# A change to a kernel

A Trainium2 kernel in raw Bass. Each change is traced through the code before it is run; then its result is given, and at the end why.

## The inputs

From the reference program:

~~~python
kernel_name = 'mk_hybrid_d1_jaxref_r8_379b2b'
~~~

The reference program's inputs, by name, type and shape:

~~~text
L0_attn_a_x: float32 [4, 512, 128]
L0_attn_a_Wq: float32 [128, 128]
L0_attn_a_Wk: float32 [128, 128]
L0_attn_a_Wv: float32 [128, 128]
L0_attn_a_Wo: float32 [128, 128]
L0_attn_a_bo: float32 [128]
L0_attn_b_A: float32 [256, 16]
L0_attn_b_Bm: float32 [256, 16]
L0_attn_b_Cm: float32 [16, 256]
L0_attn_b_Dv: float32 [256]
L0_attn_b_W_dt: float32 [256, 1]
L0_attn_b_conv_w: float32 [256, 1, 3]
L0_attn_b_W_in: float32 [512, 128]
L0_attn_b_W_out: float32 [128, 256]
L0_ffn_Wg: float32 [8, 128]
L0_ffn_bg: float32 [8]
L0_ffn_bias: float32 [8]
L0_ffn_W1: float32 [8, 512, 128]
L0_ffn_b1: float32 [8, 512]
L0_ffn_W2: float32 [8, 128, 512]
L0_ffn_b2: float32 [8, 128]
L0_ffn_Ws1: float32 [512, 128]
L0_ffn_bs1: float32 [512]
L0_ffn_Ws2: float32 [128, 512]
L0_ffn_bs2: float32 [128]
~~~

## The kernel

This version passes the check below. Parts that the changes do not touch are left out, as marked.

~~~python
from contextlib import ExitStack
import numpy as np
import concourse.bass as bass
from concourse import mybir
ALU = mybir.AluOpType
ACT = mybir.ActivationFunctionType
AX = mybir.AxisListType
F32 = mybir.dt.float32
F16 = mybir.dt.float16
I32 = mybir.dt.int32
BF16 = mybir.dt.bfloat16
P = 128
D = 128
B = 4
L = 512
TT = L // P
# ... lines 17 to 19 left out
MAX_AT = 6 * HD
E = 8
X = E + 1
F = 512
C = F // P
# ... lines 25 to 30 left out
FFNS = 2
# ... lines 32 to 45 left out
PRODUCTS = [(0, 0), (1, 0), (0, 1)]
# ... lines 47 to 56 left out
    order = [("xn", 0), ("qk", 0), ("v", 0), ("kT", 0, 0), ("qT", 0, 0), ("kT", 0, 1), ("qT", 0, 1)]
# ... lines 58 to 60 left out
        after = n + 1 < PAIRS
# ... lines 62 to 75 left out
            order += {0: [("xn", a + 1)], 1: [("qk", a + 1), ("v", a + 1)],
                      5: [("kT", a + 1, 0), ("qT", a + 1, 0)], 6: [("kT", a + 1, 1), ("qT", a + 1, 1)]}.get(p, [])
    return order + [("w", QUADS - 1), ("at", B - 1), ("wo", B - 1)]
TURN = {unit: i for i, unit in enumerate(ring_order())}
# ... lines 80 to 94 stand in the diff
ROW_AT = S_AT + NT
BASE_AT = ROW_AT + NT
ONES_AT = BASE_AT + E
# ... lines 98 to 105 stand in the diff
BANKS = 8
def bank_order():
    order = []
    def of_shared(r, b):
        return [("su", r, b, c) for c in range(C)]
# ... lines 111 to 155 left out
        ring = ring_of(unit)
# ... lines 157 to 161 left out
HOMES = homes()
def bank_of(unit):
    return HOMES[unit][0]
def count_of(unit):
    return HOMES[unit][1]
def hybrid_block_kernel(nc, x_in, wqkv_in, wo_in, bo_in, w1_in, b1_in, w2_in, b2_in, wg_in, gate_rows_in,
                        a_in, bm_in, cm_in, dv_in, wdt_in, conv_in, win_in, win_rows_in, wout_in, b1e_in, grids_in,
                        counts_in,
                        cos_in, sin_in, fold_in, ident_dram, neg_eye_in, mask_qk_in, mask_kq_in, out):
    with ExitStack() as ctx:
        def sb(name, shape, dt=F32):
            return ctx.enter_context(nc.sbuf_tensor(name, shape, dt))
        def sem(name):
            return ctx.enter_context(nc.semaphore(name))
        ps = ctx.enter_context(nc.psum_tensor("ps", [P, 8, 512], F32))
# ... lines 177 to 179 left out
        w1 = sb("w1", [P, 2, X, F], F16)
        b1 = sb("b1", [P, X * C])
        w2 = sb("w2", [P, 2, X, C, D], F16)
        b2 = sb("b2", [X, D])
# ... lines 184 to 201 left out
        wa = sb("wa", [N, 1])
        x_all = sb("x_all", [P, B, TT, D])
        bias_rows = sb("bias_rows", [P, P], BF16)
        grids = sb("grids", [P, GRIDS])
        counts = sb("counts", [P, 2, P], BF16)
        ident_f16 = sb("ident_f16", [P, P], F16)
        stats = sb("stats", [P, TT, 6])
        mean_sum = sb("mean_sum", [P, TT])
        mean_dif = sb("mean_dif", [P, TT])
        sq_sum = sb("sq_sum", [P, TT])
        mean = sb("mean", [P, NORMS, TT])
        spacer = sb("spacer", [P, 1])
# ... lines 214 to 242 left out
        route = sb("route", [P, TT, X])
# ... lines 244 to 248 left out
        idx = sb("idx", [P, FFNS, B, TT, 2], I32)
        of_row = sb("of_row", [P, TT, 2, E])
        wts_raw = sb("wts_raw", [P, TT, 2])
        wts = sb("wts", [P, FFNS, B, TT, 2])
# ... lines 253 to 259 stand in the diff
        w2_raw = arena[:, X * F:2 * X * F].rearrange("p (e c d) -> p e c d", e=X, c=C)
        tops_part = sb("tops_part", [P, 2 * PIECES])
        tops = sb("tops", [P, 4])
# ... lines 263 to 271 left out
        def part(t, at, shape, dt=F32):
            size = int(np.prod(shape)) * (1 if dt == F32 else 2) // (1 if dt == F32 else 4)
# ... lines 274 to 277 left out
        tile_row, weight_row, tile_expert = (weighed[:, NT * i:NT * (i + 1)].bitcast(I32) for i in range(4, 7))
        which = part(weighed, 7 * NT, [NT, C], BF16)
        expert_of, tiles_past, first_row, list_end = (weighed[:, NT * i:NT * (i + 1)] for i in range(4))
# ... lines 281 to 283 left out
        xrow4 = part(probs_words, 0, [B, TT, ROW], F16)
        xrow4_words = probs_words[:, 0:B * TT * ROW // 2].rearrange("p (a t w) -> p a t w", a=B, t=TT)
# ... lines 286 to 288 left out
        xrow = part(probs_words, 3584, [2, TT, ROW], F16)
        xrow_words = probs_words[:, 3584:3584 + TT * ROW].rearrange("p (a t w) -> p a t w", a=2, t=TT)
# ... lines 291 to 301 left out
        y_t = part(arena, 8064, [YT, D])
        xcv = part(probs_words, 0, [2, 2, L])
        hid16_t = part(probs_words, 2048, [HT, 2, F], F16)
# ... lines 305 to 324 left out
        xg_words = qk_words[:, 0:XG * ROW // 2].rearrange("p (a w) -> p a w", a=XG)
        over = part(v_words, 1536, [E, TILES_OF])
        past = part(v_words, 1536 + E * TILES_OF, [NT, E])
        rows_dram = [nc.dram_tensor(f"rows_dram{r}", [ROWS, ROW // 2], I32, kind="Internal") for r in range(FFNS)]
        weights_dram = nc.dram_tensor("weights_dram", [X * P, WROW], F16, kind="Internal")
        y_dram = nc.dram_tensor("y_dram", [RESULTS, D], F32, kind="Internal")
# ... lines 331 to 361 left out
        bank_free = [sem(f"bank_free{i}") for i in range(BANKS)]
        late_in = sem("late_in")
        goes_to_ready = sem("goes_to_ready")
        scale_rows_ready = sem("scale_rows_ready")
# ... lines 366 to 372 stand in the diff
        x16_ready = sem("x16_ready")
        sel_ready = sem("sel_ready")
        route_ready = sem("route_ready")
        idx_ready = sem("idx_ready")
        scattered = [sem(f"scattered{b}") for b in range(B)]
        map_ready = sem("map_ready")
        bias_ready = sem("bias_ready")
        own_high_ready = sem("own_high_ready")
        own_low_ready = sem("own_low_ready")
        xg_loaded = [sem(f"xg_loaded{i}") for i in range(XG)]
        high_t_ready = sem("high_t_ready")
        low_t_ready = sem("low_t_ready")
        y_stored = [sem(f"y_stored{i}") for i in range(YT)]
# ... lines 386 to 401 left out
        out_stored = sem("out_stored")
        x_dram = x_in.rearrange("b (t p) d -> b p t d", p=P)
        out_dram = out.rearrange("b (t p) d -> b p t d", p=P)
        attn_loads = [(wqkv, wqkv_in), (cos, cos_in), (sin, sin_in), (fold, fold_in), (neg_eye, neg_eye_in), (mask_qk, mask_qk_in),
                      (mask_kq, mask_kq_in), (wo, wo_in), (bo, bo_in)]
        ffn_loads = [(wg, wg_in), (gate_rows, gate_rows_in), (w1_raw, w1_in),
                     (b1, b1_in), (w2_raw, w2_in), (b2, b2_in), (grids, grids_in), (counts, counts_in)]
        scan_loads = [(a_mat, a_in), (bm, bm_in), (cm, cm_in), (wdt, wdt_in), (conv, conv_in),
                      ]
        def xf_of(r, b):
            return xf4[:, b] if r == 0 else xf[:, b % 2]
        def x16T_of(r, b):
            return x16T4[:, b] if r == 0 else x16T[:, b % 2]
# ... lines 415 to 442 left out
        def _(sp):
            sp.dma_start(x_all[:, 0], x_dram[0]).then_inc(x_loaded[0], 16)
            sp.dma_start(ident[:], ident_dram).then_inc(ident_in, 16)
            for dst, src in attn_loads:
                sp.dma_start(whole(dst), src).then_inc(consts_in, 16)
            sp.dma_start(x_all[:, 1], x_dram[1]).then_inc(x_loaded[1], 16)
            for dst, src in ffn_loads:
                sp.dma_start(whole(dst), src).then_inc(ffn_in, 16)
            for b in (2, 3):
                sp.dma_start(x_all[:, b], x_dram[b]).then_inc(x_loaded[b], 16)
            for dst, src in scan_loads:
                sp.dma_start(whole(dst), src).then_inc(scan_in, 16)
            sp.wait_ge(ffn_in, 16 * len(ffn_loads))
            fill = grids[:, FILL_AT:FILL_AT + ROW].bitcast(I32)
            for r in range(FFNS):
                sp.dma_start(rows_dram[r].ap().rearrange("(n p k) d -> p n (k d)", p=P, k=2),
                             fill.unsqueeze(1).broadcast_to([P, ROWS // (2 * P), ROW])).then_inc(zeroed, 16)
            of_parts = weights_dram.ap().rearrange("(x p) (w f) -> p w x f", p=P, w=2)
            sp.wait_ge(low_ready, PIECES)
            for w in range(2):
                sp.dma_start(of_parts[:, w], w1[:, w]).then_inc(weights_stored, 16)
            sp.wait_ge(roped, B)
            sp.dma_start(win, win_in).then_inc(late_in, 16)
            sp.dma_start(win_rows, win_rows_in).then_inc(late_in, 16)
            sp.dma_start(wout, wout_in).then_inc(late_in, 16)
            sp.dma_start(b1e, b1e_in).then_inc(late_in, 16)
            sp.dma_start(dv_rows, dv_in).then_inc(late_in, 16)
            def tiles(r):
                weights_at, rows_at = [], []
# ... lines 472 to 485 stand in the diff
                    if n >= XG:
# ... lines 487 to 505 stand in the diff
                for m in range(B * TT):
                    sp.dma_start(yg[:, m // TT, m % TT], y_dram.ap()[SPARE + 2 * P * m:SPARE + 2 * P * (m + 1), :].rearrange("(p k) d -> p k d", k=2)
                                 ).then_inc(gathered[m], 16)
            tiles(0)
            tiles(1)
            for m in range(B * TT):
                sp.wait_ge(combined, NEAR * TT + m + 1)
                sp.dma_start(out_dram[m // TT][:, m % TT], x_all[:, m // TT, m % TT]).then_inc(out_stored, 16)
            sp.wait_ge(out_stored, 16 * B * TT)
        @block.gpsimd
        def _(pool):
# ... lines 517 to 520 left out
            nc.gpsimd.memset(bias_rows[:].bitcast(I32), 0)
# ... lines 522 to 524 left out
            nc.gpsimd.memset(q_tok[:].bitcast(I32), 0)
            nc.gpsimd.memset(k_tok[:].bitcast(I32), 0).then_inc(pads_set, 1)
# ... lines 527 to 537 left out
            def add_bias(a):
                pool.wait_ge(xna_ready, (a + 1) * TT)
                nc.gpsimd.tensor_tensor(x_all[:, a], x_all[:, a], bo[:].unsqueeze(1).broadcast_to([P, TT, D]),
                                        ALU.add).then_inc(bias_added, 1)
# ... lines 542 to 607 left out
            def combine(b):
# ... lines 609 to 613 left out
                nc.gpsimd.tensor_tensor(x_all[:, b], x_all[:, b], yg[:, b, :, 0, :], ALU.add).then_inc(far_combined, 1)
            def residual(b):
                pool.wait_ge(xsf_ready, TT * (b + 1))
                nc.gpsimd.tensor_tensor(x_all[:, b], x_all[:, b], xsf[:, b], ALU.add).then_inc(residual_ready, 1)
            def bias_table():
                pool.wait_ge(scales_ready, 1)
                pool.wait_ge(late_in, 80)
                rows = slice(0, BIAS_ROWS)
# ... lines 622 to 631 left out
                link(nc.gpsimd.tensor_scalar(scaled, high, grids[rows, PART_AT:PART_AT + 1], None, ALU.mult))
                nc.gpsimd.tensor_tensor(bias_rows[rows, :], rest, scaled, ALU.add).then_inc(bias_ready, 1)
# ... lines 634 to 643 left out
            def scatter(r, b):
# ... lines 645 to 647 left out
                for t in range(TT):
                    for k in range(2):
                        nc.gpsimd.indirect_dma_start(rows_dram[r].ap(), bass.IndirectOffsetOnAxis(ap=idx[:, r, b, t, k:k + 1], axis=0),
                                                     xrow_words_of(r, b)[:, t, :].bitcast(I32), None).then_inc(scattered[b], 16)
            def tiles(r):
                def store(s):
                    n = r * NT + s
                    pool.wait_ge(goes_to_ready, n + 1)
                    pool.wait_ge(bank_free[bank_of(("dn", r, s))], count_of(("dn", r, s)))
                    nc.gpsimd.indirect_dma_start(y_dram.ap(), bass.IndirectOffsetOnAxis(ap=goes_to[:, n % YT:n % YT + 1], axis=0),
                                                 y_t[:, n % YT, :], None).then_inc(y_stored[n % YT], 16)
                for s in range(NT):
                    store(s)
            for b in range(B - 1):
                next_root()
            for b in range(B - 1):
                split_rows(0, b)
            bias_table()
            pool.wait_ge(zeroed, 32)
            next_root()
            scatter(0, 0)
            split_rows(0, 3)
            for b in range(1, B):
                scatter(0, b)
            tiles(0)
            scan_norm, last_norm = 2 * B, 3 * B
# ... lines 674 to 695 left out
            tiles(1)
        @block.scalar
        def _(act):
# ... lines 699 to 735 left out
            def take_high_weights(k, piece):
                raw, parts, scale = ((w1_raw, w1, up_scale), (w2_raw, w2, down_scale))[k]
# ... lines 738 to 769 left out
            def scan_constants():
                of = take2(("wa",))
                nc.scalar.copy(wa[:], ps[0:N, of, 0:1]).then_inc(bank_free[of], 1)
                of = take2(("sw",))
                nc.scalar.copy(step_w[:], ps[:, of, 0:STEP_AT + N]).then_inc(bank_free[of], 1)
            def tokens_T(b):
# ... lines 776 to 778 left out
                nc.scalar.copy(xnT2[:, b % 2, :], ps[:, of, :]).then_inc(bank_free[of], 1)
            def tokens_T_high(b):
# ... lines 781 to 786 left out
                nc.scalar.copy(x16T[:, b % 2, 0, :], ps[:, of, :]).then_inc(bank_free[of], 1)
# ... lines 788 to 800 left out
            def gates(r, b):
# ... lines 802 to 805 left out
                nc.scalar.activation(score[:, b, :, 0:E], ps[:, of, 0:TT * E].rearrange("p (t e) -> p t e", t=TT),
                                     ACT.Sigmoid, scale=1.0 / X_SCALE).then_inc(bank_free[of], 1)
            def shared_hidden(r, b, of_c=range(C)):
                g = r * B + b
                for c in of_c:
                    of = take2(("su", r, b, c))
                    if c == 0 and g >= 1:
                        act.wait_ge(own_low_ready, 2 * g)
                    nc.scalar.activation(hid[:, c, :], ps[:, of, :], ACT.Gelu, bias=b1[:, E * C + c:E * C + c + 1],
                                         scale=up_back[:]).then_inc(bank_free[of], 1)
                    if c % 2 == 1:
                        act.wait_ge(bank_free[of], count_of(("su", r, b, c)))
                        act.wait_ge(bank_free[bank_of(("su", r, b, c - 1))], count_of(("su", r, b, c - 1)))
# ... lines 819 to 826 left out
            def shared_back(r, b):
# ... lines 828 to 832 left out
                nc.scalar.activation(ownT, ps[:, of, :], ACT.Identity, scale=down_back[:]).then_inc(bank_free[of], 1)
            def route_T(r, b):
# ... lines 835 to 839 left out
                nc.scalar.copy(routeT_of(r, b), ps[0:X, of, :]).then_inc(bank_free[of], 1)
            def tiles(r):
                for s in range(NT):
                    n = r * NT + s
                    of = take2(("up", r, s))
                    if n >= HT:
                        act.wait_ge(low_t_ready, n - HT + 1)
                    nc.scalar.activation(hid_t[:, n % HT, :], ps[:, of, :], ACT.Gelu, scale=up_back[:]).then_inc(bank_free[of], 1)
                    act.wait_ge(bank_free[of], count_of(("up", r, s)))
                    if n >= HT:
                        before = ("dn", (n - HT) // NT, (n - HT) % NT)
                        act.wait_ge(bank_full[bank_of(before)], count_of(before))
                    nc.scalar.activation(hid16_t[:, n % HT, 0, :], hid_t[:, n % HT, :], ACT.Identity,
                                         scale=hid_scale[:]).then_inc(high_t_ready, 1)
            def scan_first(b):
                of = take2(("sx", b))
                nc.scalar.copy(xsT[:, b, :], ps[:, of, :]).then_inc(bank_free[of], 1)
# ... lines 857 to 868 left out
            def scan_gates(b):
                for c in (1, 0):
# ... lines 871 to 873 left out
                    if b >= 1:
                        before = ("y", b - 1, c)
                        act.wait_ge(bank_free[bank_of(before)], count_of(before))
# ... lines 877 to 949 left out
        def _(pe):
# ... lines 951 to 989 left out
            def scores(n, u):
# ... lines 991 to 996 left out
                for t in MAX_UNITS[u]:
                    keys = P * (t + 1)
                    for h in range(2):
                        rows = slice(W2 * h, W2 * h + MAX_AT)
                        pe.matmul(ps[:, to + h, o:o + keys], q1T[rows, a % 2, p, t * P:(t + 1) * P],
                                  kT[rows, a % 2, p, 0:keys], start=True, stop=False)
                    for r in range(2):
                        for h in range(2):
                            rows = slice(W2 * h, W2 * h + W2)
# ... lines 1006 to 1013 left out
            def scores_T(n, u):
# ... lines 1015 to 1019 left out
                for j in PROB_UNITS[u]:
                    size = L - P * j
                    for h in range(2):
                        rows = slice(W2 * h, W2 * h + MAX_AT + 2)
                        pe.matmul(ps[:, to + h, o:o + size], kT[rows, a % 2, p, j * P:(j + 1) * P],
                                  q2T[rows, n % 2, j * P:L], start=True, stop=False)
                    for r in range(2):
                        for h in range(2):
                            rows = slice(W2 * h, W2 * h + W2)
# ... lines 1029 to 1116 left out
            def give2(unit):
                assert AT[unit] == given[0], unit
                given[0] += 1
                if count_of(unit) > 1:
                    pe.wait_ge(bank_free[bank_of(unit)], count_of(unit) - 1)
                return bank_of(unit)
            def read2(unit):
                pe.wait_ge(bank_free[bank_of(unit)], count_of(unit))
            def full(unit, mm):
                mm.then_inc(bank_full[bank_of(unit)], 1)
            def stay_awake(to, products):
                for _ in range(products):
                    pe.matmul(ps[:, to, :], ident_f16[:], w1[:, 0, 0, :], start=True, stop=True, skip_group_check=True)
# ... lines 1130 to 1183 left out
            def route_T(r, b):
                to = give2(("rt", r, b))
                pe.wait_ge(route_ready, r * B + b + 1)
                for t in range(TT):
                    mm = pe.transpose(ps[0:X, to, t * P:(t + 1) * P], route[:, t, :], ident[:])
                full(("rt", r, b), mm)
            def shared_down(r, b):
                g = r * B + b
                to = give2(("sd", r, b))
                stay_awake(to, 3)
                for c in range(C):
                    if c % 2 == 0:
                        pe.wait_ge(own_low_ready, g * 2 + c // 2 + 1)
                    for k, (w, v) in enumerate(PRODUCTS):
                        mm = pe.matmul(ps[:, to, :], w2[:, w, E, c, :], hid16_of(b)[:, v, c, :], start=(c == 0 and k == 0),
                                       stop=(c == C - 1 and k == 2))
                full(("sd", r, b), mm)
            def own_outputs(r, b):
                to = give2(("ba", r, b))
                read2(("rt", r, b))
                for t in range(TT):
                    pe.matmul(ps[:, to, t * D:(t + 1) * D], routeT_of(r, b)[:, t * P:(t + 1) * P], b2[:], start=(t == 0), stop=False,
                              skip_group_check=True)
                read2(("sd", r, b))
                for t in range(TT):
                    mm = pe.matmul(ps[:, to, t * D:(t + 1) * D], ownT[:, t * P:(t + 1) * P], ident[:], start=False, stop=True,
                                   skip_group_check=True)
# ... lines 1211 to 1227 stand in the diff
                    pe.wait_ge(xg_loaded[n % XG], 16 * (n // XG + 1))
                    half = ps[:, to, 0:P].bitcast(F16)
                    for v in range(2):
                        mm = pe.transpose(half[:, v * P:(v + 1) * P], xg[:, n % XG, v * D:(v + 1) * D], ident_f16[:])
                    full(("tr", r, s), mm)
                def up(s):
                    n = r * NT + s
                    to = give2(("up", r, s))
                    pe.matmul(ps[:, to, :], bias_rows[0:BIAS_ROWS, :], which[0:BIAS_ROWS, s, :].unsqueeze(2).broadcast_to([BIAS_ROWS, C, P]),
                              start=True, stop=False, skip_group_check=True)
                    pe.wait_ge(wt_loaded[s % WT], 16 * (r * len(range(s % WT, NT, WT)) + s // WT + 1))
                    read2(("tr", r, s))
                    for c in range(C):
                        for w, v in PRODUCTS:
                            mm = pe.matmul(ps[:, to, c * P:(c + 1) * P], w1t[:, s % WT, w, c * P:(c + 1) * P], xgT[:, n % GT, v, :], start=False, stop=(v == 1), skip_group_check=True)
# ... lines 1243 to 1258 stand in the diff
                        turn(k)
                    if 1 <= k <= NT:
                        up(k - 1)
                    if k >= LAG:
                        down(k - LAG)
            def scan_first(b):
                to = give2(("sx", b))
                if b == 0:
                    for q in range(3):
                        stay_awake(to, 6)
                        pe.wait_ge(y_stored[(NT - 3 + q) % YT], 16 * len(range((NT - 3 + q) % YT, NT, YT)))
                    stay_awake(to, 6)
                    pe.wait_ge(gathered[0], 16)
                    stay_awake(to, 4)
                    for t in range(TT):
                        pe.wait_ge(combined, t + 1)
                        stay_awake(to, 2)
                    for ready in (var_ready, rstd_ready):
                        pe.wait_ge(ready, 2 * B + 1)
                        stay_awake(to, 3)
# ... lines 1279 to 1282 left out
            def scan_step(b):
                to = give2(("dt", b))
                stay_awake(to, 2)
# ... lines 1286 to 1303 left out
            def scan_outputs(b):
                pe.wait_ge(state_ready, b + 1)
                for c in range(2):
                    mm = pe.matmul(ps[:, bank_of(("y", b, c)), :], cm[:, c * P:(c + 1) * P], state[:, b % 2, :], start=False, stop=True,
                                   skip_group_check=True)
                    full(("y", b, c), mm)
            def scan_project_back(b):
                to = give2(("mo", b))
                stay_awake(to, 3)
                for c in (1, 0):
                    read2(("y", b, c))
                    for t in range(TT):
                        mm = pe.matmul(ps[:, to, t * D:(t + 1) * D], z_of(b)[:, c, t * P:(t + 1) * P], wout[:, c, :],
                                       start=(c == 1 and t == 0), stop=(c == 0), skip_group_check=True)
# ... lines 1318 to 1340 left out
            choice(1)
            tokens_T(0, 3)
            gates(0, 3)
# ... lines 1344 to 1356 stand in the diff
            scan_conv(0)
            scan_direct(0)
            scan_first(1)
# ... lines 1360 to 1404 left out
            ranks(1, 3)
            shared_up(1, 3, second_half)
            own_outputs(1, 2)
# ... lines 1408 to 1414 stand in the diff
                def __init__(self, semaphore):
                    self.semaphore, self.n = semaphore, 0
                def __call__(self, ins):
# ... lines 1418 to 1427 left out
            def norm_stats(src, link, scale=1.0, of_tiles=False, minus=False):
# ... lines 1429 to 1435 left out
                nc.vector.tensor_tensor(mean_sum[:], mean_e, mean_o, ALU.add)
                nc.vector.tensor_tensor(mean_dif[:], mean_e, mean_o, ALU.subtract)
                link(nc.vector.scalar_tensor_tensor(sq_sum[:], sq_e, D * EPS, sq_o, ALU.add, ALU.add))
                nc.vector.tensor_scalar(mean[:, at], mean_sum[:], -0.5 if minus else 0.5, None, ALU.mult)
                link(nc.vector.scalar_tensor_tensor(mean_dif[:], mean_dif[:], 0.25 / scale ** 2, mean_dif[:], ALU.mult, ALU.mult))
                nc.vector.scalar_tensor_tensor(var_eps[:, at], sq_sum[:], 1.0 / (D * scale ** 2), mean_dif[:], ALU.mult,
                                               ALU.add).then_inc(var_ready, 1)
# ... lines 1443 to 1516 left out
            def attention_post(a):
                of = take(("wo", a))
                dve.wait_ge(bias_added, a + 1)
                nc.vector.tensor_tensor(x_all[:, a].rearrange("p t d -> p (t d)"), ps[:, of, :],
                                        x_all[:, a].rearrange("p t d -> p (t d)"),
                                        ALU.add).then_inc(slot_free[slot_of(("wo", a))], 1)
# ... lines 1523 to 1538 left out
            def take_low_weights(k, piece):
                raw, parts, scale = ((w1_raw, w1, up_scale), (w2_raw, w2, down_scale))[k]
# ... lines 1541 to 1622 left out
            def tokens_split(b):
                dve.wait_ge(bank_free[bank_of(("gx", 0, b))], count_of(("gx", 0, b)))
# ... lines 1625 to 1627 left out
            def tokens_low(b):
                dve.wait_ge(bank_free[bank_of(("gx", 1, b))], count_of(("gx", 1, b)))
                nc.vector.tensor_tensor(x16T[:, b % 2, 1, :], xnT2[:, b % 2, :], x16T[:, b % 2, 0, :], ALU.subtract).then_inc(x16_ready, 1)
            def choose(r, b):
                g = r * B + b
                sc = score[:, b]
                dve.wait_ge(bank_free[bank_of(("gg", r, b))], count_of(("gg", r, b)))
# ... lines 1635 to 1646 left out
                nc.vector.tensor_scalar(sel[:], left[:, :, 0:E], -1.5, None, ALU.is_lt).then_inc(sel_ready, 1)
# ... lines 1648 to 1650 left out
            def place(r, b):
# ... lines 1652 to 1658 left out
                nc.vector.tensor_tensor(filled_rows[:], earlier[:, TT], filled_rows[:], ALU.add).then_inc(bank_free[of], 1)
# ... lines 1660 to 1674 left out
            def map_tiles(r):
                dve.wait_ge(bank_free[bank_of(("gr", r, B - 1))], count_of(("gr", r, B - 1)))
                post_link(nc.vector.tensor_tensor(n_of[:], filled_rows[:], grids[:, BASE_AT:BASE_AT + E], ALU.subtract))
                post_link(nc.vector.tensor_tensor(over[:], n_of[:].unsqueeze(2).broadcast_to([P, E, TILES_OF]),
                                                  grids[:, 0:TILES_OF].unsqueeze(1).broadcast_to([P, E, TILES_OF]), ALU.is_gt))
                post_link(nc.vector.tensor_reduce(tiles_of[:], over[:], AX.X, ALU.add))
                post_link(nc.vector.tensor_tensor_scan(tiles_to[:], grids[:, ONES_AT:ONES_AT + E], tiles_of[:], 0.0, ALU.mult, ALU.add))
                post_link(nc.vector.tensor_tensor(past[:], tiles_to[:].unsqueeze(1).broadcast_to([P, NT, E]),
                                                  grids[:, S_AT:S_AT + NT].unsqueeze(2).broadcast_to([P, NT, E]), ALU.is_le))
                post_link(nc.vector.tensor_reduce(expert_of[:], past[:], AX.X, ALU.add))
                post_link(nc.vector.tensor_tensor(past[:], past[:], tiles_of[:].unsqueeze(1).broadcast_to([P, NT, E]), ALU.mult))
                post_link(nc.vector.tensor_reduce(tiles_past[:], past[:], AX.X, ALU.add))
                post_link(nc.vector.scalar_tensor_tensor(first_row[:], expert_of[:], float(B * L), grids[:, ROW_AT:ROW_AT + NT],
                                                         ALU.mult, ALU.add))
                post_link(nc.vector.scalar_tensor_tensor(first_row[:], tiles_past[:], -float(P), first_row[:], ALU.mult, ALU.add))
                nc.vector.tensor_scalar(list_end[:], expert_of[:], float(B * L), float(B * L), ALU.mult, ALU.add)
                for c in range(C):
                    nc.vector.tensor_scalar(which[:, :, c], expert_of[:], grids[:, MOD_AT + c:MOD_AT + c + 1], None, ALU.is_equal)
                nc.vector.tensor_copy(tile_expert[:], expert_of[:])
                nc.vector.tensor_scalar(weight_row[:], expert_of[:], float(P), None, ALU.mult)
                nc.vector.tensor_copy(tile_row[:], first_row[:]).then_inc(map_ready, 1)
            def shared_low(r, b):
                g = r * B + b
                for half in range(2):
                    two = slice(2 * half, 2 * half + 2)
                    dve.wait_ge(own_high_ready, g * 2 + half + 1)
                    nc.vector.scalar_tensor_tensor(hid16_of(b)[:, 1, two], hid[:, two], hid_scale[:], hid16_of(b)[:, 0, two], ALU.mult,
                                                   ALU.subtract).then_inc(own_low_ready, 1)
            def shared_add(r, b):
                x_flat = x_all[:, b].rearrange("p t d -> p (t d)")
                of = take2(("ba", r, b))
                nc.vector.tensor_tensor(x_flat, ps[:, of, :], x_flat, ALU.add).then_inc(bank_free[of], 1)
                dve.wait_ge(bank_free[of], count_of(("ba", r, b)))
            def tiles(r):
# ... lines 1709 to 1727 stand in the diff
                    nc.vector.scalar_tensor_tensor(hid16_t[:, n % HT, 1, :], hid_t[:, n % HT, :], hid_scale[:],
                                                   hid16_t[:, n % HT, 0, :], ALU.mult, ALU.subtract).then_inc(low_t_ready, 1)
                def results(s):
                    n = r * NT + s
# ... lines 1732 to 1738 stand in the diff
                    if 1 <= k - 1 <= NT:
                        low(k - 2)
                    if k >= LAG:
                        results(k - LAG)
            def combine(r, b):
                x = x_all[:, b]
                for s in range(TT + 2):
                    m = (r * NEAR + b) * TT + s
                    if s < TT:
                        dve.wait_ge(gathered[b * TT + s], 16 * (r + 1))
                        nc.vector.scalar_tensor_tensor(x[:, s, :], yg[:, b, s, 0, :], wts[:, r, b, s, 0:1], x[:, s, :],
                                                       ALU.mult, ALU.add).then_inc(first_added, 1)
                    if 1 <= s <= TT:
                        dve.wait_ge(first_added, m)
                        nc.vector.scalar_tensor_tensor(x[:, s - 1, :], yg[:, b, s - 1, 1, :], wts[:, r, b, s - 1, 1:2], x[:, s - 1, :],
                                                       ALU.mult, ALU.add).then_inc(combined, 1)
# ... lines 1755 to 1766 left out
            def scan_steps(b):
                of = take2(("dt", b))
                dve.wait_ge(step_ready, b + 1)
                dve.wait_ge(bank_free[bank_of(("wa",))], count_of(("wa",)))
                nc.vector.tensor_scalar(decay, step, wa[:, 0:1], None, ALU.mult)
                nc.vector.tensor_tensor(u_in, step, ps[0:N, of, :], ALU.mult).then_inc(bank_free[of], 1)
                dve.wait_ge(bank_free[of], count_of(("dt", b)))
                if b >= 2:
                    dve.wait_ge(bank_full[bank_of(("y", b - 2, 1))], count_of(("y", b - 2, 1)))
                nc.vector.tensor_tensor_scan(state[:, b % 2, :], decay, u_in, 0.0, ALU.mult,
                                             ALU.add).then_inc(state_ready, 1)
            def scan_conv(b):
# ... lines 1779 to 1783 left out
                for c in range(2):
                    of = bank_of(("xc", b, c))
                    ins = nc.vector.scalar_tensor_tensor(xcv[:, b % 2, c, 0:L - 1], ps[:, of, 1:L], conv[:, c, 2:3],
                                                         xcv[:, b % 2, c, 0:L - 1], ALU.mult, ALU.add).then_inc(bank_free[of], 1)
            def scan_diff(b):
                for c in range(2):
                    of = take2(("y", b, c))
                    dve.wait_ge(bank_free[bank_of(("xc", b, c))], count_of(("xc", b, c)))
# ... lines 1792 to 1794 left out
            def scan_z(b):
                for k, c in enumerate((1, 0)):
# ... lines 1797 to 1802 left out
                    nc.vector.tensor_tensor(z_of(b)[:, c, :], diff[:, c, :], ps[:, of, :], ALU.add).then_inc(bank_free[of], 1)
            def scan_back(b):
# ... lines 1805 to 1807 left out
                nc.vector.tensor_tensor(x_flat, ps[:, of, :], x_flat, ALU.add).then_inc(bank_free[of], 1)
                dve.wait_ge(bank_free[of], count_of(("mo", b)))
# ... lines 1810 to 1813 left out
            def experts_of(b):
                choose(0, b)
                place(0, b)
# ... lines 1817 to 1875 left out
            place(1, 2)
            shared_add(1, 1)
            shared_low(1, 2)
# ... lines 1879 to 1887 stand in the diff
                combine(1, b)
def shape_constants():
    inv_freq = (1.0 / np.float32(10000.0) ** (np.arange(0, HD, 2, dtype=np.float32) / np.float32(HD))).astype(np.float32)
    ang = np.arange(L, dtype=np.float32)[:, None] * inv_freq[None, :]
    cos = np.repeat(np.cos(ang), 2, axis=-1)
    sin = np.repeat(np.sin(ang), 2, axis=-1) * np.where(np.arange(HD) % 2 == 0, -1.0, 1.0)
    scale = np.array([1.0 / HD, 1.0])[:, None]
    def table(a):
        a = np.broadcast_to(a.reshape(TT, P, 1, HD), (TT, P, 2, HD)) * scale
        return a.transpose(1, 0, 2, 3).astype(np.float32)
    def halves(a):
        return np.tile(a.reshape(2, W2, P).transpose(1, 0, 2), (2, 1, 1)).astype(mybir.dt.np(BF16))
    later = np.arange(P)[None, :] > np.arange(P)[:, None]
    rows = np.arange(P)
    grids = np.zeros((P, GRIDS), np.float32)
    grids[:, 0:TILES_OF] = P * np.arange(TILES_OF)
    grids[:, S_AT:S_AT + NT] = np.arange(NT)
    grids[:, ROW_AT:ROW_AT + NT] = P * np.arange(NT)
    grids[:, BASE_AT:BASE_AT + E] = B * L * np.arange(E)
    grids[:, ONES_AT:ONES_AT + E] = 1.0
    for c in range(C):
# ... lines 1909 to 1915 stand in the diff
        "fold": np.tile(np.eye(Q * VW, dtype=np.float32).reshape(2, 2, VW, Q * VW).transpose(1, 0, 2, 3).reshape(Q * VW, Q * VW), (2, 1)),
        "ident": np.eye(P, dtype=np.float32),
        "neg_eye": halves(NEG_ROOT * np.eye(P)),
        "mask_qk": halves(-NEG_ROOT * later), "mask_kq": halves(-NEG_ROOT * later.T),
    }
def kernel(**inputs):
    import concourse.bacc as bacc
    from concourse.bass_utils import run_bass_kernel_spmd
    a = {k: np.asarray(v) for k, v in inputs.items()}
    w1 = np.concatenate([a["L0_ffn_W1"], a["L0_ffn_Ws1"][None]], 0)
    w2 = np.concatenate([a["L0_ffn_W2"], a["L0_ffn_Ws2"][None]], 0)
    b1 = np.concatenate([a["L0_ffn_b1"], a["L0_ffn_bs1"][None]], 0)
    b2 = np.concatenate([a["L0_ffn_b2"], a["L0_ffn_bs2"][None]], 0)
    arrays = {
        "x": a["L0_attn_a_x"],
        "wqkv": np.concatenate([a["L0_attn_a_Wq"].T, a["L0_attn_a_Wk"].T, a["L0_attn_a_Wv"].T], 1),
        "wo": a["L0_attn_a_Wo"].T,
        "bo": np.repeat(a["L0_attn_a_bo"][None], P, 0),
        "w1": w1.transpose(2, 0, 1),
        "b1": b1.reshape(X * C, P).T,
        "w2": w2.reshape(X, D, C, P).transpose(3, 0, 2, 1),
        "b2": b2,
        "wg": a["L0_ffn_Wg"].T,
        "gate_rows": np.repeat(np.stack([a["L0_ffn_bg"], a["L0_ffn_bias"]])[:, None], TT, 1),
# ... lines 1940 to 1942 left out
        "dv": np.repeat(a["L0_attn_b_Dv"][None], P, 0),
# ... lines 1944 to 1948 left out
        "b1e": np.tile(a["L0_ffn_b1"].reshape(E * C, P), (3, 1)),
# ... lines 1950 to 1961 left out
~~~

## The check

Each version is built for the chip and then run in the instruction-level simulator with its race detector on. The run must end, and the outputs must be finite and agree with the reference within bounds. A version can fail by a data race, a semaphore race, a deadlock, NaN or inf, wrong values, a read of memory that it has not written, or a refusal by the build. The simulator fills memory that was never written with NaN and refuses most reads of bytes that still belong to an earlier tile.

## Change 1, to the kernel above

~~~diff
--- before.py
+++ after.py
@@ -80,15 +80,15 @@
 NT = 2 * B * L // P + E - 1
 ROWS = 17 * 1024
 ROW = 2 * D + 4
-SPARE = P * NT + 2
+SPARE = 2 * P + 2
 RESULTS = SPARE + 2 * B * L
 TILES_OF = B * L // P
 XG, GT, HT, YT = 7, 3, 3, 8
 LAG = 3
 WT = 8
 WROW = 2 * F
-GROUP = 13
-FIRST = 26
+GROUPS = (0, 4, 13, 26, NT)
+EXPERTS = (0, 13, 26, NT)
 IN_RANGE = "a tile's expert is a count of at most E, its rows lie below E + 1 lists"
 BIAS_ROWS = 3 * E * C
 S_AT = TILES_OF
@@ -98,8 +98,7 @@
 MOD_AT = ONES_AT + E
 PART_AT = MOD_AT + C
 TOK_AT = PART_AT + 3
-SPARE_AT = TOK_AT + B * TT
-FILL_AT = SPARE_AT + NT
+FILL_AT = TOK_AT + B * TT
 GRIDS = FILL_AT + ROW
 NEAR = 2
 NORMS = 8
@@ -253,7 +252,6 @@
         n_of = sb("n_of", [P, E])
         tiles_of = sb("tiles_of", [P, E])
         tiles_to = sb("tiles_to", [P, E])
-        result_row = sb("result_row", [P, YT])
         goes_to = sb("goes_to", [P, YT], I32)
         arena = sb("arena", [P, 2 * X * F])
         w1_raw = arena[:, 0:X * F].rearrange("p (e f) -> p e f", e=X)
@@ -366,7 +364,6 @@
         zeroed = sem("zeroed")
         weights_stored = sem("weights_stored")
         wt_loaded = [sem(f"wt_loaded{i}") for i in range(WT)]
-        address_ready = sem("address_ready")
         post_step = sem("post_step")
         xf_ready = sem("xf_ready")
         rows_ready = sem("rows_ready")
@@ -472,14 +469,16 @@
                 def numbers(of, top):
                     return nc.values_load_multi_w_load_instructions(of, engines=[mybir.EngineType.SP], min_val=0, max_val=top,
                                                                     skip_runtime_bounds_check_because=IN_RANGE)[1]
+                def weights_from(s):
+                    end = min([g for g in GROUPS if g > s])
+                    weights_at.extend(numbers(weight_row[0:1, s:end], E * P))
+                def rows_from(s):
+                    end = min([g for g in GROUPS if g > s])
+                    rows_at.extend(numbers(tile_row[0:1, s:end], ROWS - P))
                 def load_weights(s):
                     if s >= WT:
                         before = ("up", r, s - WT)
                         sp.wait_ge(bank_full[bank_of(before)], count_of(before))
-                    if s == WT // 2:
-                        sp.wait_ge(own_low_ready, 2 * (r + 1) * B)
-                    if s % GROUP == 0:
-                        weights_at.extend(numbers(weight_row[0:1, s:s + GROUP], E * P))
                     sp.dma_start(wt[:, s % WT, :], weights_dram.ap()[bass.ds(weights_at[s], P), :]).then_inc(wt_loaded[s % WT], 16)
                 def load_rows(s):
                     n = r * NT + s
@@ -487,19 +486,27 @@
                         sp.wait_ge(goes_to_ready, n - XG + 1)
                         before = ("tr", (n - XG) // NT, (n - XG) % NT)
                         sp.wait_ge(bank_full[bank_of(before)], count_of(before))
-                    if s % GROUP == 0:
-                        rows_at.extend(numbers(tile_row[0:1, s:s + GROUP], ROWS - P))
                     sp.dma_start(xg_words[:, n % XG, :].bitcast(I32), rows_dram[r].ap()[bass.ds(rows_at[s], P), :]).then_inc(xg_loaded[n % XG], 16)
                 sp.wait_ge(map_ready, r + 1)
                 sp.wait_ge(weights_stored, 16 * 2)
+                weights_from(0)
                 sp.wait_ge(bank_full[bank_of(("sd", r, B - 2))], count_of(("sd", r, B - 2)))
-                load_weights(0)
+                for s in range(WT // 2):
+                    load_weights(s)
+                rows_from(0)
+                sp.wait_ge(own_low_ready, 2 * (r + 1) * B)
                 for b in range(B):
                     sp.wait_ge(scattered[b], 16 * 2 * TT * (r + 1))
-                for s in range(NT + 2):
+                for s in range(GROUPS[1]):
+                    load_rows(s)
+                for s in range(GROUPS[1], NT + 1):
                     if s < NT:
+                        if s in GROUPS:
+                            rows_from(s)
                         load_rows(s)
-                    if s >= 2 and s - 1 < NT:
+                    if s - 1 in GROUPS:
+                        weights_from(s - 1)
+                    if s > GROUPS[1]:
                         load_weights(s - 1)
                 for q in range(YT):
                     sp.wait_ge(y_stored[q], 16 * len(range(q, (r + 1) * NT, YT)))
@@ -1211,17 +1218,20 @@
                 full(("ba", r, b), mm)
             def experts_of(s, end):
                 return list(nc.values_load_multi_w_load_instructions(tile_expert[0:1, s:end], engines=[mybir.EngineType.PE], min_val=0, max_val=E,
-                                                                skip_runtime_bounds_check_because=IN_RANGE)[1])
-            def tiles(r):
-                pe.wait_ge(map_ready, r + 1)
+                                                                     skip_runtime_bounds_check_because=IN_RANGE)[1])
+            def tiles(r, expert):
                 pe.wait_ge(bias_ready, 1)
                 to = bank_of(("tr", r, 0))
                 pe.wait_ge(bank_free[to], count_of(("tr", r, 0)) - 1)
-                stay_awake(to, 6)
-                expert = experts_of(0, FIRST)
+                stay_awake(to, 4)
+                if r == 1:
+                    pe.wait_ge(map_ready, r + 1)
+                    for k in range(2):
+                        stay_awake(to, 4)
+                        expert.extend(experts_of(EXPERTS[k], EXPERTS[k + 1]))
                 for b in range(B - 2, B):
                     pe.wait_ge(scattered[b], 16 * 2 * TT * (r + 1))
-                    stay_awake(to, 6)
+                    stay_awake(to, 6 if r == 1 else 2)
                 def turn(s):
                     to = give2(("tr", r, s))
                     n = r * NT + s
@@ -1243,16 +1253,15 @@
                     full(("up", r, s), mm)
                 def down(s):
                     n = r * NT + s
-                    if s == FIRST:
-                        expert.extend(experts_of(FIRST, NT))
+                    if s == EXPERTS[2]:
+                        expert.extend(experts_of(s, NT))
                     to = give2(("dn", r, s))
-                    halves = ps[:, to, 0:2 * D].rearrange("p (w d) -> p w d", w=2)
                     pe.wait_ge(low_t_ready, n + 1)
                     for c in range(C):
                         parts = w2[:, :, bass.ds(expert[s], 1), c, :].rearrange("p w o d -> p w (o d)")
-                        pe.matmul(halves, hid16_t[:, n % HT, 0, c * P:(c + 1) * P], parts, start=(c == 0), stop=False, skip_group_check=True)
-                        mm = pe.matmul(halves[:, 0, :], hid16_t[:, n % HT, 1, c * P:(c + 1) * P], parts[:, 0, :], start=False,
-                                       stop=(c == C - 1), skip_group_check=True)
+                        for w, v in PRODUCTS:
+                            mm = pe.matmul(ps[:, to, 0:D], hid16_t[:, n % HT, v, c * P:(c + 1) * P], parts[:, w, :], start=(c == 0 and w == 0 and v == 0),
+                                           stop=(c == C - 1 and v == 1), skip_group_check=True)
                     full(("dn", r, s), mm)
                 for k in range(NT + LAG):
                     if k < NT:
@@ -1344,13 +1353,17 @@
             choice(2)
             shared_up(0, 1)
             choice(3)
+            first_experts = []
             for b in range(B):
                 shared_down(0, b)
                 if b + 2 < B:
                     shared_up(0, b + 2)
+                if b >= B - 2:
+                    pe.wait_ge(map_ready, 1)
+                    first_experts.extend(experts_of(EXPERTS[b - 2], EXPERTS[b - 1]))
                 own_outputs(0, b)
             scan_constants()
-            tiles(0)
+            tiles(0, first_experts)
             first_half, second_half = range(0, 2), range(2, C)
             scan_first(0)
             scan_step(0)
@@ -1408,7 +1421,7 @@
             route_T(1, 3)
             shared_down(1, 3)
             own_outputs(1, 3)
-            tiles(1)
+            tiles(1, [])
         @block.vector
         def _(dve):
             class Links:
@@ -1709,19 +1722,16 @@
                 def turned(s):
                     n = r * NT + s
                     dve.wait_ge(xg_loaded[n % XG], 16 * (n // XG + 1))
-                    nc.vector.scalar_tensor_tensor(result_row[:, n % YT:n % YT + 1], xg_words[:, n % XG, D:D + 1], list_end[:, s:s + 1],
-                                                   xg_words[:, n % XG, D + 1:D + 2], ALU.is_lt, ALU.add).then_inc(address_ready, 1)
+                    if n >= YT:
+                        dve.wait_ge(y_stored[n % YT], 16 * (n // YT))
+                    nc.vector.scalar_tensor_tensor(goes_to[:, n % YT:n % YT + 1], xg_words[:, n % XG, D:D + 1], list_end[:, s:s + 1],
+                                                   xg_words[:, n % XG, D + 1:D + 2], ALU.is_lt, ALU.add).then_inc(goes_to_ready, 1)
                     of = take2(("tr", r, s))
                     if n >= GT:
                         before = ("up", (n - GT) // NT, (n - GT) % NT)
                         dve.wait_ge(bank_full[bank_of(before)], count_of(before))
                     nc.vector.tensor_copy(xgT[:, n % GT].rearrange("p v s -> p (v s)"),
                                           ps[:, of, 0:P].bitcast(F16)).then_inc(bank_free[of], 1)
-                    dve.wait_ge(address_ready, n + 1)
-                    if n >= YT:
-                        dve.wait_ge(y_stored[n % YT], 16 * (n // YT))
-                    nc.vector.tensor_scalar(goes_to[:, n % YT:n % YT + 1], result_row[:, n % YT:n % YT + 1],
-                                            grids[:, SPARE_AT + s:SPARE_AT + s + 1], None, ALU.max).then_inc(goes_to_ready, 1)
                 def low(s):
                     n = r * NT + s
                     dve.wait_ge(high_t_ready, n + 1)
@@ -1732,7 +1742,7 @@
                     of = take2(("dn", r, s))
                     if n >= YT:
                         dve.wait_ge(y_stored[n % YT], 16 * (n // YT))
-                    nc.vector.tensor_reduce(y_t[:, n % YT, :], ps[:, of, 0:2 * D].rearrange("p (w d) -> p d w", w=2), AX.X, ALU.add).then_inc(bank_free[of], 1)
+                    nc.vector.tensor_copy(y_t[:, n % YT, :], ps[:, of, 0:D]).then_inc(bank_free[of], 1)
                 for k in range(NT + LAG):
                     if k < NT:
                         turned(k)
@@ -1879,9 +1889,9 @@
             tokens_low(3)
             choose(1, 3)
             place(1, 3)
+            map_tiles(1)
             shared_low(1, 3)
             shared_add(1, 2)
-            map_tiles(1)
             shared_add(1, 3)
             tiles(1)
             for b in range(B):
@@ -1909,7 +1919,9 @@
         grids[:, MOD_AT + c] = np.where((rows < BIAS_ROWS) & (rows % C == c), rows // C % E, -1)
     grids[:, PART_AT:PART_AT + 3] = rows[:, None] // (E * C) == np.arange(3)[None, :]
     grids[:, TOK_AT:TOK_AT + B * TT] = SPARE + 2 * (rows[:, None] + P * np.arange(B * TT))
-    grids[:, SPARE_AT:SPARE_AT + NT] = 2 + rows[:, None] + P * np.arange(NT)
+    for i in range(2):
+        grids[:, FILL_AT + i * ROW // 2 + D] = ROWS
+        grids[:, FILL_AT + i * ROW // 2 + D + 1] = 2 + 2 * rows + i
     return {
         "grids": grids, "counts": np.stack([later, np.ones((P, P))], 1).astype(mybir.dt.np(BF16)),
         "cos": table(cos), "sin": table(sin),
~~~

### Trace

1. The hunks, in order.
   - Constants: `SPARE` goes from `P * NT + 2` to `2 * P + 2`. `GROUPS` and `EXPERTS` replace `GROUP` and `FIRST`. The `SPARE_AT` columns go.
   - `result_row` and `address_ready` go.
   - SP `tiles`: new load order for `wt` and `xg`, and register loads in groups.
   - PE `tiles`: expert registers are passed in, and `down` becomes three products into 128 columns of the `dn` bank.
   - PE main order: a `map_ready` wait at b = 2 and 3.
   - DVE `turned` writes `goes_to` directly. `results` becomes a copy.
   - `map_tiles(1)` moves two calls earlier.
   - The fill rows in `grids` get words D and D + 1.

2. SP loop. NT = 2·4·512/128 + 7 = 39, so `GROUPS` = (0, 4, 13, 26, 39).
   - Weights 0..3 are loaded, then the `own_low_ready` wait, then rows 0..3.
   - s = 4: `rows_from(4)` gives 4..12 and rows 4 are loaded. `if s > GROUPS[1]` is false.
   - s = 5: rows 5, then `weights_from(4)`, then weights 4.
   - s = 14: rows 14, then `weights_from(13)`, then weights 13.
   - s = 39: only weights 38.
   - Each index is in its list before use. The removed wait `if s == WT // 2` stands before weights 4 as `sp.wait_ge(own_low_ready, 2 * (r + 1) * B)`. Slot reuse is still guarded by the `up` and `tr` bank counts. This closes.

3. Can SP and PE wait on each other? Rows s need turn s−7. Weights s−1 need up s−9. PE issues turn k before up k−1. At k = 14, up 13 needs weights 13, which SP issues after rows 14; those need only turn 7 and its address. No cycle shows.

4. PE registers. For r = 0, `first_experts` gets 0..12 at b = 2 and 13..25 at b = 3. `down(26)` extends it with 26..38. For r = 1 the same ranges follow `pe.wait_ge(map_ready, r + 1)`. Does the early wait before `own_outputs(0, 2)` deadlock? DVE would have to need that output before `map_tiles(0)`, and its r = 0 order is left out, so nothing is charged here. For r = 1, `map_tiles(1)` precedes `shared_add(1, 2)` and needs `gr`, not `ba`. The scratch aliases of `past` and `over` are only partly printed.

5. `down`. The first product has c = 0, w = 0, v = 0 and starts the group. (1,0) and (0,1) add to the same 128 fp32 columns. By the Trainium skill's PSUM page, the first matmul clears the bits of its bank and the later ones add. The last (c = 3, v = 1) carries the increment. DVE copies `ps[:, of, 0:D]` after `take2`. Sound.

6. `goes_to`. The write now waits `y_stored[n % YT]` ≥ 16·(n // 8) first. At n = 8 that needs store 0, whose result is made at k = 3, so there is no hang. Pool reads slot n%8 after `pool.wait_ge(goes_to_ready, n + 1)`. SP's reuse of `xg` is guarded by the same semaphore, now raised by the very instruction that reads the words. Closed.

7. Which rows of `y_dram` do the stores now hit? `goes_to` = (word D < `list_end`) + word D+1. Real rows reach `SPARE + 2·token` plus 0 or 1, as `yg` reads from `SPARE + 2 * P * m`. Unwritten rows hold the fill: D = 17408 and D+1 = 2 + 2p + i. The fill view `(n p k) d` makes the row index n·256 + 2p + k. An empty row therefore goes to 2 + (row mod 256), the same for every expert and tile. The deleted `SPARE_AT` columns gave 2 + p + 128·s, distinct for every s of a pass.

8. Do two stores then write the same bytes? List bases are multiples of 2048. Take expert e with 500 rows: its fourth tile holds rows 384..511, with rows 500..511 empty. They map to 500 mod 256 = 244, so destinations are 246..257. If the next expert has 490 rows, its fourth tile is 4 tiles later, and its empty rows go to 236..257. Rows 246..257 are common. Any two last tiles of equal parity share their upper padding rows. Eight experts holding 4096 rows have last tiles some 4 or 5 apart.

9. What orders store n+4 after store n? `store` waits `goes_to_ready` and the `dn` bank. DVE waits `y_stored` only for n+4−8 = n−4. SP's row loads wait on turns and addresses. So nothing waits for store n; only stores 8 apart are ordered. Does one Pool queue order them? The Trainium skill's DMA page says two DMAs through the same queue are not ordered in their writes, and only the completion semaphore orders them. The two indirect writes to the same DRAM rows stay open.

10. Unused tiles. Tiles past the total have `expert_of` = 8, so first_row = 16384 + 128·j and `list_end` = 8·2048 + 2048 = 18432. Now 17408 < 18432 is true and 1 is added.
    - j = 0 writes 3..130.
    - j = 1 writes 131..258.
    - j = 2 writes 3..130 again, two tiles after j = 0, with no wait between.
    
    With 4096 rows in 8 lists the total is about 36 tiles, so about three are unused.

11. Row 258 equals `SPARE`, the first result of token 0, which `combine` reads. With at least two unused tiles, j = 1 writes it. Its x words are taken as the fill's zeros, since the hunk sets only words D and D + 1, and no `MOD_AT` value equals 8, so the bias is zero and y is zero. That zero lands on token 0's real result, in order if the tiles are far apart and in a race if they are close. In the previous version the largest spare row was 2 + 127 + 128·38 = 4993, below its `SPARE` of 4994.

12. Forecast. Loads, registers and PSUM trace clean where printed. The spare destinations do not: stores within eight tiles write the same `y_dram` rows unordered, first at an early pair of last tiles and again at the unused tiles. The overwrite of row 258 comes later, and would give finite wrong values if the detector took Pool's stores as ordered. The DRAM race is met first.

Verdict before the run: it fails with a data race (chance of passing: 21 in 100).

### Result

The version failed with a data race.

~~~text
RaceCondition: Single-core race (core 0)
WRITE(y_dram) without proper synchronization with prior op WRITE(y_dram) that updates y_stored7 to 64, but this WRITE only waited on y_stored7 >= 48. Both are SDMA packets (numbered per (queue, engine) ring, over the whole run, in the order their producers registered them): prior is packet #63 on SWDGE queue 0 (qPoolDynamic) engine 8; current is packet #68 on SWDGE queue 0 (qPoolDynamic) engine 8: same ring (engine 8), but no packet from #63 up to (not including) #68 carries DMB or WB, and a bit on the later packet itself orders nothing before it. Remedy: DMB or WB on the earlier packet (or on [cut]
Prior Instruction I-1950 :  PL DMACopy out=[dt.float32@y_dram_set:[[128, 4354], [1, 128]]] in=[dt.float32@arena_set+8960:[[9216, 128], [1, 128]], dt.int32@goes_to_set+7:[[8, 128], [1, 1]], R[Pool_last_index_1948]] queue=qPoolDynamic mode=Copy oob_is_err=True cce_op=AluOpType.bypass single_packet=False ant_dge_precooked=False  update:S[y_stored7]+=16
Current Instruction I-1975 :  PL DMACopy out=[dt.float32@y_dram_set:[[128, 4354], [1, 128]]] in=[dt.float32@arena_set+8576:[[9216, 128], [1, 128]], dt.int32@goes_to_set+4:[[8, 128], [1, 1]], R[Pool_last_index_1973]] queue=qPoolDynamic mode=Copy oob_is_err=True cce_op=AluOpType.bypass single_packet=False ant_dge_precooked=False  update:S[y_stored4]+=16
~~~

## Trying a fix

Step 9 found it. The prior write's `y_stored7` at 64 is store 31; the current one, updating `y_stored4`, is store 36, which inherited only 48, store 23. The repair must order every pair sharing spare rows; step 11's row 258 is mended too.

~~~diff
--- before.py
+++ after.py
@@ -662,4 +662,6 @@
                     pool.wait_ge(goes_to_ready, n + 1)
                     pool.wait_ge(bank_free[bank_of(("dn", r, s))], count_of(("dn", r, s)))
+                    if n >= 1:
+                        pool.wait_ge(y_stored[(n - 1) % YT], 16 * ((n - 1) // YT + 1))
                     nc.gpsimd.indirect_dma_start(y_dram.ap(), bass.IndirectOffsetOnAxis(ap=goes_to[:, n % YT:n % YT + 1], axis=0),
                                                  y_t[:, n % YT, :], None).then_inc(y_stored[n % YT], 16)
@@ -1921,5 +1923,5 @@
     grids[:, TOK_AT:TOK_AT + B * TT] = SPARE + 2 * (rows[:, None] + P * np.arange(B * TT))
     for i in range(2):
-        grids[:, FILL_AT + i * ROW // 2 + D] = ROWS
+        grids[:, FILL_AT + i * ROW // 2 + D] = 2 * ROWS
         grids[:, FILL_AT + i * ROW // 2 + D + 1] = 2 + 2 * rows + i
     return {
~~~

Each store now starts after the full count of the one before, so shared spare rows are written in order across both passes. Store n - 1 never needs store n, so no cycle arises. The fill word 34816 exceeds 18432, so spare rows end at 257. The remaining risk is a fault in pass 1 that the race hid, such as the scratch of the moved `map_tiles(1)`, whose aliases are partly unprinted. Chance of passing: 83 in 100.

The patched version passed the check.

The run confirms that no two stores to `y_dram` race once each waits for the full count of the one before; it was not run on a chip. The wait cures the race but adds more order than needed: stores that share no spare row are serialized too, so their overlap is given up. `2 * ROWS` keeps spare rows at or below 257, but no run tested that hunk alone.

## Why change 1 failed

Two writes of the same DRAM bytes need a completion wait between them or different destinations. By the Trainium skill's DMA page, one queue orders no writes; only the full semaphore count does. Before the change, the `SPARE_AT` maximum gave every tile of a pass its own spare rows.

A store of tile 36 waits for `results(36)`, which DVE runs after `turned(38)`, the last `turned` of the pass. The `y_stored` waits made by then reach store 30 (38 − 8), so tile 31 stays open.

Row 258 has its own rule: the largest spare row, with any added 1, must stay below `SPARE`.

On a chip the order of the reported pair is equally open, but its shared bytes lie in rows below `SPARE`, which `yg` never loads: for this pair only the checker objects. Row 258 is another matter (not run).

The trace in hindsight. The forecast of a data race was right, and by the real cause. Steps 7 to 9 decided it: destinations repeat mod 256 and no wait orders all the stores that lie close together.

Step 9 is false in "only stores 8 apart are ordered" and in its n−4, and step 12 in "within eight tiles". `store(s)` waits for `results(s)`, which DVE runs after `turned(s + 3)`, and that has waited for store s − 5. So stores 5 apart are ordered up to s = 35, and store n+4 is covered up to store n−1, still not n. The last three tiles, 36 to 38, have no `turned(s + 3)` in their pass, so 31 against 36 is the first pair 5 apart that is open.

Step 12 is false in "first at an early pair of last tiles": the message stops at tile 31 against tile 36, late in the first pass.

Step 7's "the same for every expert and tile" leaves out the unused tiles, whose destinations are 1 higher, as step 10 finds.

Step 9's open doubt is settled: the checker does not let queue order stand in for a wait between two writes of the same DRAM rows.

Step 11's second fault, row 258 = `SPARE` overwritten with zero, showed in no run. The patched version lacks it: the fill word 34816 is not below 18432, so no 1 is added and the spare rows end at 257.

Step 4 and the `goes_to` values of real rows in step 7 rest on left-out lines.

To carry over. When a change alters the scatter destinations of padding rows, compute the destination of padding in two different tiles and ask whether a wait orders stores closer together than the buffer ring; then check the largest spare row, with every added offset, against the first real one.
